# A change to a kernel

A Trainium2 kernel in raw Bass. Each change is traced through the code before it is run; then its result is given, and at the end why.

## The inputs

The reference program's inputs, by name, type and shape:

~~~text
x: float32 [3125, 64]
src: int32 [53125]
dst: int32 [53125]
edge_attr_8: float32 [53125, 8]
L0_gnn_Wq: float32 [64, 64]
L0_gnn_bq: float32 [64]
L0_gnn_Wk: float32 [64, 64]
L0_gnn_bk: float32 [64]
L0_gnn_Wv: float32 [64, 64]
L0_gnn_bv: float32 [64]
L0_gnn_Wo: float32 [64, 64]
L0_gnn_bo: float32 [64]
L1_gnn_W_P_w: float32 [64, 128]
L1_gnn_W_P_b: float32 [128]
L1_gnn_W_pos: float32 [1, 128]
L1_gnn_qT: float32 [2, 128, 128]
L1_gnn_kT: float32 [2, 128, 128]
L1_gnn_vT: float32 [2, 128, 128]
L1_gnn_ln_scale: float32 [2, 128]
L1_gnn_ln_bias: float32 [2, 128]
L1_gnn_inv_w: float32 [128, 64]
L1_gnn_inv_b: float32 [64]
~~~

## The kernel

This version passes the check below. Parts that the changes do not touch are left out, as marked.

~~~python
import itertools
from contextlib import ExitStack
import concourse.bass as bass
from concourse import mybir
P = 128
N = 3125
E = 53125
D0, H0 = 64, 8
DM, H1 = 128, 4
LAYERS = 2
NB = -(-N // P)
NPAD = NB * P
TG = 4
SLOTS = 4
RING = 10
# ... lines 16 to 18 left out
PB = 512 // VW0
NP = -(-NB // PB)
BIG = 1.0e38
CB = 4
EC = -(-E // P)
TAIL = E - (EC - 1) * P
EG = 4
NEG = EC // EG
# ... lines 27 to 30 left out
T = 440
NG = T // TG
# ... lines 33 to 35 left out
PC = EC // 4
STEPS = 3
CG = EC // EG
# ... lines 39 to 42 left out
C = -(-NB // CB)
OWN = [(c, range(c * CB, min(c * CB + CB, NB))) for c in range(C)]
FIRST = [OWN[C - 1]] + OWN[:C - 1]
assert NB % CB == 1 and N % P and ENDS[-1] == NEG and NPAD - N < P
assert T * P + P > E + NB * (P - 1) and T % BC == 0 and BC % TG == 0
assert EC % 4 == 0 and PC % EG == 0 and T * (LOW - 1) < 1 << 24 and NPAD * P < LOW * LOW and T <= 512
def turned_groups(g):
    per, first = 4 * (2 * NB + 1) // STEPS // 4, 4 * NG // 4
    at = lambda n: min(CG, max(0, (n - per) * CG // (first - per - 3)))
    return range(at(g), at(g + 1))
assert turned_groups(NG - 4).stop == CG and 4 <= INV * EG // 2
assert all(m // (PC // EG) < (g + 1) * STEPS // (2 * NB + 1) for g in range(NG) for m in turned_groups(g))
def build(nc, x, src, dst, edge_attr, wq, bq, wk, bk, wv, bv, wo, bo, wp, wpb, wpos, qT, kT, vT,
# ... lines 56 to 62 left out
    with ctx:
# ... lines 64 to 67 left out
        def sem(name):
            return ctx.enter_context(nc.semaphore(name))
# ... lines 70 to 75 left out
        kv1_d = [dram(f"kv1_{l}_d", [NPAD, 2 * DM]) for l in range(LAYERS)]
        ident = sb("ident", [P, P])
# ... lines 78 to 81 left out
        after = sb("after", [P, P])
# ... lines 83 to 87 left out
        rows0 = sb("rows0", [P, EC], i32)
# ... lines 89 to 91 left out
        tiles = sb("tiles", [P, T], i32)
        blk0, off0, blk1 = tiles[0:1, :], tiles[32:33, :], tiles[64:65, :]
        span0 = sb("span0", [1, HI], i32)
        lane1 = sb("lane1", [P, EC], f16)
        low1 = sb("low1", [P, EC], f16)
        high1 = sb("high1", [P, EC], f16)
# ... lines 98 to 103 stand in the diff
            at = [taken]
            def take(*shape, dt=f32):
                size = 1
                for n in shape:
                    size *= n
                words = size if dt in (f32, i32) else -(-size // 2)
# ... lines 110 to 120 left out
        src1, dst1 = take(EC, dt=i32), take(EC, dt=i32)
        digit_i = take(EC, dt=i32)
        khi, klo = take(EC, dt=f16), take(EC, dt=f16)
        keyc = take(EC)
# ... lines 125 to 141 left out
        step0 = take(NP - 1, T)[32:33]
        attr = work[:, P:P + EC * H0].rearrange("p (a b) -> p a b", a=EC)
        kvst = attr.rearrange("p a b -> p (a b)")[:, 0:NB * 2 * D0].rearrange("p (a b) -> p a b", a=NB)
        take = taker(arena, 0)
        hs_early, sq_early = take(NB, D0), take(NB, D0)
        take = taker(arena, FREE * TG * D0)
        blk_f = take(EC, dt=f16)
# ... lines 149 to 151 left out
        word_i = take(EC, dt=i32)
        A1 = take(NB, EC, dt=f16)
        M1 = take(NB, PC)
        place1 = take(EC, dt=i32)
        place_f = take(EC)
# ... lines 157 to 161 left out
        emb = take(NB, DM)
        res = take(NB, DM)
        embT = take(2, CB * P)
        stats = take(2, CB, 6)
        moments = take(NB, 2)
        qkv = take(NB, 3 * DM)
        hs, sq = take(NB, D0), take(NB, D0)
        more_kv = [take(TG, 2 * DM) for _ in range(RING - SLOTS)]
# ... lines 170 to 173 left out
        prod = take(2, TG, DM)
        vw = take(3, TG, DM)
        take = taker(work, 2 * TG * P)
        bwd = take(H0 + 1, T + 2)
        take = taker(work, 2 * TG * P + 4 * BC * P // 2 + 2 * TG * DM)
        vw0 = take(2, TG, VW0)
        take = taker(work, 2 * TG * P + 4 * BC * P // 2 + 2 * TG * DM)
        lanes = take(2 * INV, EG, P, dt=f16)
        xs = sb("xs", [P, NB, D0])
        mean = sb("mean", [P, NB])
        var = sb("var", [P, NB])
        W0 = sb("W0", [D0 + 1, 3 * D0])
        Wo = sb("Wo", [D0 + 1, D0])
        Wp = sb("Wp", [D0 + 2, DM])
        W1 = sb("W1", [P, LAYERS, 3, DM])
        lns = sb("lns", [P, LAYERS])
        lnb = sb("lnb", [P, LAYERS])
        lns_bc = sb("lns_bc", [P, DM])
        lnb_bc = sb("lnb_bc", [P, DM])
        invw = sb("invw", [P, D0])
        invb = sb("invb", [P, D0])
        eps = sb("eps", [P, 1])
        kv = sb("kv", [P, SLOTS, TG, 2 * DM])
        ring = [kv[:, n, :, :] for n in range(SLOTS)] + more_kv
        kv_flat = kv[:, :, :, :].rearrange("p a b c -> p (a b c)")
        hT = kv_flat[0:D0 + 2, 0:NPAD]
        near = SLOTS * TG * 2 * D0
        kv_near = kv_flat[:, 0:near].rearrange("p (a b c) -> p a b c", a=SLOTS, b=TG)
        take = taker(kv_flat, near)
        stairs = take(INV, EG, T, dt=f16)
        take = taker(kv_flat, near)
        turned = [take(T) for _ in range(4)]
        fwd = kv_flat[:, 0:(H0 + 1) * (T + 2)].rearrange("p (h t) -> p h t", h=H0 + 1)
        R = sb("R", [P, SLOTS, TG, P])
# ... lines 208 to 211 left out
        chunk_f, chunk_b = take(H0 + 1, NB), take(H0 + 1, NB)
        meets, whole = take(NB), take(NB)
        meets_h, whole_h = take(H0, NB), take(H0, NB)
        CH = NB * H0 // 2
# ... lines 216 to 218 left out
        red = sb("red", [P, 2, TG * H0])
        wts = sb("wts", [P, 3, TG, H1])
        rden = sb("rden", [P, NB, H0])
        PS = ctx.enter_context(nc.psum_tensor("PS", [P, 8 * 512], f32))
        banks = [PS[:, n * 512:(n + 1) * 512] for n in range(8)]
# ... lines 224 to 252 left out
        s_sc0 = sem("s_sc0")
# ... lines 254 to 266 left out
        s_stair = sem("s_stair")
        s_turn1 = sem("s_turn1")
        s_x = sem("s_x")
        s_w = sem("s_w")
        s_zero = sem("s_zero")
        s_var = sem("s_var")
# ... lines 273 to 278 stand in the diff
        s_tab0 = sem("s_tab0")
        s_t0 = sem("s_t0")
        s_t0s = sem("s_t0s")
        s_t0d = sem("s_t0d")
        s_gate = sem("s_gate")
        s_RT0 = sem("s_RT0")
# ... lines 285 to 301 left out
        s_sum0 = sem("s_sum0")
        s_o = sem("s_o")
        s_rows = sem("s_rows")
        s_xb = sem("s_xb")
        s_out = sem("s_out")
        s_S1 = sem("s_S1")
        s_seg1 = sem("s_seg1")
# ... lines 309 to 317 stand in the diff
        s_tab1 = sem("s_tab1")
        s_clear = sem("s_clear")
        s_dist1 = sem("s_dist1")
        s_R1 = sem("s_R1")
        s_RT1 = sem("s_RT1")
# ... lines 323 to 336 left out
        s_kv0 = sems("s_kv0_", SLOTS)
        s_kv1 = sems("s_kv1_", RING)
# ... lines 339 to 341 left out
        def vstep(ins):
            vcount[0] += 1
            ins.then_inc(s_v, 1)
            nc.vector.wait_ge(s_v, vcount[0])
# ... lines 346 to 349 left out
        def since(eng, semaphore, value):
            if value > 0:
                eng.wait_ge(semaphore, value)
# ... lines 353 to 361 left out
        def loads_sync(sp):
            most = (EC - 1) * P
            sp.wait_ge(s_tail, 1)
            for to, at in ((src1, src), (dst1, dst)):
                sp.dma_start(to[:, 0:EC - 1], at[0:most].rearrange("(p t) -> p t", p=P)).then_inc(s_ends, 16)
                sp.dma_start(to[0:TAIL, EC - 1:EC], at[most:E].rearrange("(p t) -> p t", t=1)
                             ).then_inc(s_ends, 16)
            load_x(sp)
            sp.dma_start(attr[:, 0:EC - 1, :], edge_attr[0:most].rearrange("(p t) h -> p t h", p=P)
                         ).then_inc(s_attr, 16)
            sp.dma_start(attr[0:TAIL, EC - 1, :], edge_attr[most:E]).then_inc(s_attr, 16)
# ... lines 373 to 375 left out
        def sorted_sync(sp):
            sp.wait_ge(s_sc0, 16 * EC)
            sp.wait_ge(s_tab0, 16 * C)
# ... lines 379 to 381 left out
        iota_h = iota16[:, 0:HI].unsqueeze(1).to_broadcast([P, EG, HI])
        iota_l = iota16[:, :].unsqueeze(1).to_broadcast([P, EG, P])
        def onehots(g, b):
            cols = slice(g * EG, g * EG + EG)
            nc.vector.tensor_tensor(A16[:, b, :, :], iota_h, khi[:, cols].unsqueeze(2).to_broadcast([P, EG, HI]),
                                    ALU.is_equal)
            nc.vector.tensor_tensor(B16[:, b, :, :], iota_l, klo[:, cols].unsqueeze(2).to_broadcast([P, EG, P]),
# ... lines 389 to 396 left out
        def payload_vector(dve):
# ... lines 398 to 400 left out
            nc.vector.tensor_copy(S0[:, 0:EC, 1:2].bitcast(i32), src1.unsqueeze(2)).then_inc(s_pay, 1)
        def sort_vector(dve):
# ... lines 403 to 409 left out
            nc.vector.tensor_tensor(seed, incl, cnt, ALU.subtract).then_inc(s_seed, 1)
# ... lines 411 to 452 left out
        def rows_vector(dve, q):
# ... lines 454 to 468 left out
            nc.vector.tensor_tensor(rows0[:, last - n:last], ln, at, ALU.add).then_inc(s_row, 1)
# ... lines 470 to 531 left out
        def payload_scalar(act):
# ... lines 533 to 535 left out
            nc.scalar.copy(S0[0:TAIL, EC - 1, 2:W0P], attr[0:TAIL, EC - 1, :]).then_inc(s_paya, 1)
            act.wait_ge(s_paya, 1)
        def sort_scalar(act):
# ... lines 539 to 544 left out
            def transposed(g, b):
                act.wait_ge(s_at, g + 1)
                nc.scalar.copy(AT[:, b, :, :], ATP).then_inc(s_ats, 1)
            def table(n, slot):
                act.wait_ge(s_h, n)
                nc.scalar.copy(Hs[:, slot, 0:P], H).then_inc(s_hs, 1)
# ... lines 551 to 565 left out
        def scatter0_gpsimd(gp, q):
            gp.wait_ge(s_row, q + 1)
            for c in range((ENDS[q] - SIZES[q]) * EG, ENDS[q] * EG):
                n = P if c < EC - 1 else TAIL
                gp.indirect_dma_start(
                    out=sorted_d, out_offset=bass.IndirectOffsetOnAxis(ap=rows0[0:n, c:c + 1], axis=0),
                    in_=S0[0:n, c, :], in_offset=None).then_inc(s_sc0, 16)
        def scatters_gpsimd(gp):
            gp.wait_ge(s_fill, 16)
            gp.wait_ge(s_pay, 1)
            gp.wait_ge(s_paya, 1)
# ... lines 577 to 607 left out
        def group_step(dve, k, n):
            cols = slice(k * PC, (k + 1) * PC)
            if n < NB:
# ... lines 611 to 614 left out
                nc.vector.tensor_tensor_scan(M1[:, n, :], ones1, A1[:, n, cols], base1[:, n:n + 1],
                                             ALU.mult, ALU.add).then_inc(s_scan1, 1)
            elif n < 2 * NB:
# ... lines 618 to 621 left out
                nc.vector.tensor_tensor(M1[:, b, :], M1[:, b, :], A1[:, b, cols], ALU.mult).then_inc(s_place1, 1)
# ... lines 623 to 658 left out
        def turned_vector(dve):
            dve.wait_ge(s_turn1, CG)
            sums, words = turned[0:2], turned[2:4]
            word, none, word_n = sums[0], words[0], words[1].bitcast(i32)
            for n in range(2):
                done = nc.vector.tensor_copy(sums[n], STAIRS[n])
            vstep(done)
            for n in range(2):
                nc.vector.tensor_tensor(words[n][:, 0:1], sums[n][:, 0:1], sums[n][:, T - 1:T], ALU.add)
                done = nc.vector.tensor_tensor(words[n][:, 1:T], sums[n][:, 1:T], sums[n][:, 0:T - 1], ALU.subtract)
            vstep(done)
            vstep(nc.vector.scalar_tensor_tensor(word, words[1], float(LOW), words[0], ALU.mult, ALU.add))
            vstep(nc.vector.tensor_scalar(none, word, 0.0, float(FAR), ALU.is_equal, ALU.mult))
            vstep(nc.vector.tensor_scalar(word, word, 0.5, -1.0, ALU.mult, ALU.add))
            vstep(nc.vector.tensor_scalar(word_n, word, 0.0, None, ALU.max))
            vstep(nc.vector.tensor_scalar(S1[:, :, 0:1], word_n.unsqueeze(2), P - 1, None, ALU.bitwise_and))
            vstep(nc.vector.tensor_tensor(S1[:, :, 0:1], S1[:, :, 0:1], none.unsqueeze(2), ALU.add))
            nc.vector.tensor_scalar(S1[:, :, 1:2], word_n.unsqueeze(2), 7, None,
# ... lines 677 to 692 left out
        def constants_gpsimd(gp):
            kw = dict(allow_small_or_imprecise_dtypes=True)
            nc.gpsimd.memset(src1[:, EC - 1:EC], NPAD)
            nc.gpsimd.memset(dst1[:, EC - 1:EC], NPAD).then_inc(s_tail, 1)
            nc.gpsimd.memset(xs[:, NB - 1:NB, :], 0.0).then_inc(s_zero, 1)
# ... lines 698 to 704 left out
        def constants_vector(dve):
# ... lines 706 to 709 left out
            nc.vector.tensor_scalar(ident[:, :], diff, 0.0, None, ALU.is_equal)
# ... lines 711 to 713 left out
            nc.vector.tensor_scalar(node[:, :], diff[:, 0:1], -1.0, None, ALU.mult)
            nc.vector.tensor_scalar(above[:, :], diff, 0.0, None, ALU.is_gt).then_inc(s_mask, 1)
            dve.wait_ge(s_mask, 1)
        def load_weights(sp):
# ... lines 718 to 722 left out
            for n, (m, v) in enumerate(((wq, bq), (wk, bk), (wv, bv))):
# ... lines 724 to 727 left out
            w(Wp[0:D0, :], wp)
            w(Wp[D0:D0 + 1, :], rowv(wpb))
            w(Wp[D0 + 1:D0 + 2, :], wpos)
            for l in range(LAYERS):
                for n, m in enumerate((qT, kT, vT)):
                    w(W1[:, l, n, :], m[l])
# ... lines 734 to 736 left out
            w(lnb_bc[:, :], ln_bias[0].partition_broadcast(P))
            w(invw[:, :], inv_w)
            w(invb[:, :], inv_b.partition_broadcast(P))
        wcount = [0]
        def load_x(sp):
            sp.wait_ge(s_zero, 1)
# ... lines 743 to 751 stand in the diff
                                          mean[:, :].unsqueeze(2).to_broadcast([P, NB, D0]), ALU.subtract))
# ... lines 753 to 779 stand in the diff
                since(pe, s_pjs, b - 3)
                nc.tensor.matmul(banks[b % 4][:, 0:3 * D0], hT[0:D0 + 1, b * P:(b + 1) * P], W0[:, :], start=True,
                                 stop=True).then_inc(s_pj, 1)
        def project0_scalar(act):
            for b in range(NB):
                act.wait_ge(s_pj, b + 1)
                nc.scalar.copy(q0[:, b, :], banks[b % 4][:, 0:D0])
                nc.scalar.copy(kvst[:, b, :], banks[b % 4][:, D0:3 * D0]).then_inc(s_pjs, 1)
        def tables0_sync(sp):
            for c, own in OWN:
# ... lines 790 to 792 left out
        def gather0_gpsimd(gp):
            gp.wait_ge(s_tab0, 16 * C)
            gp.wait_ge(s_head, 16)
            for g in range(NG):
                if g == HEAD:
                    gp.wait_ge(s_S, 16)
                since(gp, s_prod0, g - SLOTS + 1)
                since(gp, s_vc, g - SLOTS + 1)
                for j in range(TG):
                    t = g * TG + j
                    gp.indirect_dma_start(
                        out=kv_near[:, g % SLOTS, j, :], out_offset=None, in_=kv0_d,
                        in_offset=bass.IndirectOffsetOnAxis(ap=S0[:, t, 1:2].bitcast(i32), axis=0)
                    ).then_inc(s_kv0[g % SLOTS], 16)
        def seg0_vector(dve):
# ... lines 808 to 810 left out
            nc.vector.tensor_tensor(seg0[:, :], nodes, blk_bc, ALU.subtract).then_inc(s_seg0, 1)
# ... lines 812 to 815 left out
            nc.vector.tensor_scalar(gate0[:, 1:T], gate0[:, 1:T], 2 * BIG, -BIG, ALU.mult, ALU.add).then_inc(s_gate, 1)
            dve.wait_ge(s_t0, 1)
            nc.vector.tensor_copy(segT, banks[7][0:T // 4, :].rearrange("p (a e) -> p a e", a=4)).then_inc(s_t0s, 1)
        def seg_tensor(pe, seg, ready, turned):
            pe.wait_ge(ready, 1)
            n = T // 4
            for a in range(4):
                done = nc.tensor.transpose(banks[7][0:n, a * P:(a + 1) * P], seg[:, a * n:(a + 1) * n],
                                           ident[:, :])
            done.then_inc(turned, 1)
# ... lines 826 to 829 left out
        def spread0_sync(sp):
            for u in range(T // BC):
                since(sp, s_RT0, (u - 3) * (BC // TG))
                sp.dma_start(segb[:, u % 4, :], segT0_d[u * BC:(u + 1) * BC, :].rearrange("t e -> (t e)")
                             .partition_broadcast(P)).then_inc(s_segb0[u % 4], 16)
        def a_vector(dve):
            def one_hot_t(g):
                u = g // (BC // TG)
                dve.wait_ge(s_segb0[u % 4], 16 * (u // 4 + 1))
                since(dve, s_qe0, g - 1)
# ... lines 840 to 845 left out
            for g in range(NG):
                if g + 1 < NG:
                    one_hot_t(g + 1)
                dve.wait_ge(s_kv0[g % SLOTS], 16 * TG * (g // SLOTS + 1))
                dve.wait_ge(s_qe0, g + 1)
                since(dve, s_red0, g - 1)
                nc.vector.tensor_tensor(prod[:, g % 2, :, 0:D0], kv_near[:, g % SLOTS, :, 0:D0],
                                        banks[g % 2][:, 0:TG * D0].rearrange("p (j c) -> p j c", j=TG),
                                        ALU.mult).then_inc(s_prod0, 1)
                dve.wait_ge(s_prod0, g + 1)
                since(dve, s_lg0, g - 1)
                nc.vector.tensor_reduce(red[:, g % 2, :].rearrange("p (j h) -> p j h", j=TG),
                                        prod[:, g % 2, :, 0:D0].rearrange("p j (h d) -> p j h d", h=H0),
# ... lines 859 to 861 left out
                nc.vector.scalar_tensor_tensor(
                    at, red[:, g % 2, :].rearrange("p (j h) -> p j h", j=TG), (D0 // H0) ** -0.5, at,
                    ALU.mult, ALU.add).then_inc(s_lg0, 1)
# ... lines 865 to 889 left out
        def a_scalar(act):
            for g in range(NG):
                act.wait_ge(s_kv0[g % SLOTS], 16 * TG * (g // SLOTS + 1))
                nc.scalar.copy(values[:, g * TG:(g + 1) * TG, :], kv_near[:, g % SLOTS, :, D0:2 * D0]).then_inc(s_vc, 1)
# ... lines 894 to 908 left out
        def max_vector(dve):
            dve.wait_ge(s_vc, NG)
            dve.wait_ge(s_gate, 1)
            dve.wait_ge(s_lg0, NG)
# ... lines 913 to 931 left out
            nc.vector.tensor_copy(meets_h, meets.unsqueeze(1).to_broadcast([P, H0, NB])).then_inc(s_link, 1)
# ... lines 933 to 952 left out
            into = banks[5][:, 0:2 * NB * H0].rearrange("p (k h b) -> p k h b", k=2, h=H0)
            for b in range(NB):
                at = fwd[:, 0:H0, ds(places0[b] + 1, 1)]
                vlag(nc.vector.tensor_tensor(at, at, into[:, 0, :, b:b + 1], ALU.max))
                at = bwd[:, 0:H0, ds(places0[b + 1], 1)]
# ... lines 958 to 960 left out
            vstep(nc.vector.tensor_tensor(fwd[:, 0:H0, 1:T + 1], fwd[:, 0:H0, 1:T + 1],
                                          bwd[:, 0:H0, 1:T + 1], ALU.max))
            nc.vector.tensor_tensor(LGT, LGT, fwd[:, 0:H0, 1:T + 1], ALU.subtract).then_inc(s_shift, 1)
        def max_tensor(pe):
            pe.wait_ge(s_ends_l, 1)
            nc.tensor.matmul(banks[6][:, 0:NB], after[:, :], chunk_f[:, H0, :], start=True,
                             stop=True).then_inc(s_line, 1)
            def turn(bank, pair):
                for n, rows_h in enumerate(pair):
                    flat = rows_h[:, 0:H0, :].rearrange("p h b -> p (h b)")
                    for k in range(2):
                        done = nc.tensor.transpose(bank[0:CH, (n * 2 + k) * P:(n * 2 + k + 1) * P],
                                                   flat[:, k * CH:(k + 1) * CH], ident[:, :])
                return done
            turn(banks[7], (chunk_f, chunk_b)).then_inc(s_turn, 1)
            pe.wait_ge(s_link, 1)
            turn(banks[4], (whole_h, meets_h)).then_inc(s_turn, 1)
            pe.wait_ge(s_carry, 1)
            for k in range(2):
                for a in range(2):
                    done = nc.tensor.transpose(banks[5][:, (k * 2 + a) * CH:(k * 2 + a + 1) * CH], carry[:, k, a, :],
                                               ident[0:CH, 0:CH])
            done.then_inc(s_carries, 1)
        def max_scalar(act):
            for n in range(2):
                act.wait_ge(s_turn, n + 1)
                nc.scalar.copy(lines[:, 2 * n:2 * n + 2, :, :],
# ... lines 988 to 993 left out
        def b_vector(dve):
            dve.wait_ge(s_ex, 1)
            vstep(nc.vector.memset(vw0[:, :, :, D0 + H0:VW0], 0.0))
            for g in range(NG):
                since(dve, s_sum0, g - SLOTS + 1)
                for j in range(TG):
                    t = g * TG + j
                    done = nc.vector.tensor_scalar(R[:, g % SLOTS, j, :], iota[:, :], seg0[:, t:t + 1], None,
                                                   ALU.is_equal)
                done.then_inc(s_R0, 1)
                since(dve, s_sum0, g - 1)
                nc.vector.tensor_tensor(
                    vw0[:, g % 2, :, 0:D0].rearrange("p j (h d) -> p j h d", h=H0),
                    values[:, g * TG:(g + 1) * TG, :].rearrange("p j (h d) -> p j h d", h=H0),
                    S0[:, g * TG:(g + 1) * TG, 2:W0P].unsqueeze(3).to_broadcast([P, TG, H0, D0 // H0]),
                    ALU.mult).then_inc(s_vw0, 1)
        def b_scalar(act):
            for g in range(NG):
                since(act, s_sum0, g - 1)
                nc.scalar.copy(vw0[:, g % 2, :, D0:D0 + H0], S0[:, g * TG:(g + 1) * TG, 2:W0P]).then_inc(s_wb, 1)
        def b_tensor(pe):
            pe.wait_ge(s_clear0, 1)
            for g in range(NG):
                places = load_tensor(off0, g, NP * 512 - VW0)
                pe.wait_ge(s_R0, g + 1)
                pe.wait_ge(s_vw0, g + 1)
                pe.wait_ge(s_wb, g + 1)
                for j in range(TG):
                    done = nc.tensor.matmul(PS[:, ds(places[j], VW0)], R[:, g % SLOTS, j, :], vw0[:, g % 2, j, :],
                                            start=False, stop=True, skip_group_check=True)
                done.then_inc(s_sum0, 1)
# ... lines 1025 to 1058 stand in the diff
            dve.wait_ge(s_t1, 1)
            nc.vector.tensor_copy(segT, banks[7][0:T // 4, :].rearrange("p (a e) -> p a e", a=4)).then_inc(s_t1s, 1)
        def seg1_sync(sp):
            sp.wait_ge(s_t1s, 1)
            sp.dma_start(segT1_d.rearrange("(a p) e -> p a e", a=4), segT).then_inc(s_t1d, 16)
            sp.wait_ge(s_t1d, 16)
# ... lines 1065 to 1071 left out
        def tables1_sync(sp, l):
            ready = l * NB
            for c, own in (FIRST if l else OWN):
                ready += len(own)
                sp.wait_ge(s_qkv, ready)
                sp.dma_start(kv1_d[l][own[0] * P:(own[-1] + 1) * P].rearrange("(b p) c -> p b c", p=P),
# ... lines 1078 to 1122 stand in the diff
        DEN = PS[:, NB * DM:NB * (DM + H1)]
        def clear_vector(dve, l):
            dve.wait_ge(s_qkv, (l + 1) * NB)
            for n in range(7):
                done = nc.vector.memset(banks[n], 0.0)
            done.then_inc(s_clear, 1)
        def gather1_gpsimd(gp, l):
            if l == 0:
                gp.wait_ge(s_S1, 1)
            gp.wait_ge(s_tab1, 16 * C * (l + 1))
            for g in range(NG):
                n = l * NG + g
                s = n % RING
                since(gp, s_vw1, n - RING + 1)
                for j in range(TG):
                    t = g * TG + j
                    gp.indirect_dma_start(
                        out=ring[s][:, j, :], out_offset=None, in_=kv1_d[l],
                        in_offset=bass.IndirectOffsetOnAxis(ap=S1[:, t, 1:2], axis=0)).then_inc(s_kv1[s], 16)
        def c_vector(dve, l):
            def one_hot_t(g):
                n = l * NG + g
                if g % (BC // TG) == 0:
                    u = n // (BC // TG)
                    dve.wait_ge(s_segb1[u % 4], 16 * (u // 4 + 1))
                since(dve, s_qe1, n - 1)
# ... lines 1149 to 1151 left out
            def logits(g):
                n = l * NG + g
                s = n % RING
                dve.wait_ge(s_kv1[s], 16 * TG * (n // RING + 1))
                dve.wait_ge(s_qe1, n + 1)
                nc.vector.tensor_tensor(prod[:, g % 2, :, :], ring[s][:, :, 0:DM],
                                        banks[7].rearrange("p (j c) -> p j c", j=TG),
                                        ALU.mult).then_inc(s_prod1, 1)
                dve.wait_ge(s_prod1, n + 1)
                since(dve, s_exp1, n - 1)
# ... lines 1162 to 1167 left out
            def weigh(g):
                n = l * NG + g
                s = n % RING
                dve.wait_ge(s_exp1, n + 1)
                since(dve, s_sum1, n - 2)
                nc.vector.tensor_tensor(
                    vw[:, n % 3, :, :].rearrange("p j (h d) -> p j h d", h=H1),
                    ring[s][:, :, DM:2 * DM].rearrange("p j (h d) -> p j h d", h=H1),
                    wts[:, n % 3, :, :].unsqueeze(3).to_broadcast([P, TG, H1, DM // H1]),
                    ALU.mult).then_inc(s_vw1, 1)
            one_hot_t(0)
            for g in range(NG):
                if g + 1 < NG:
                    one_hot_t(g + 1)
                if g < NG - 1:
# ... lines 1183 to 1185 left out
            logits(NG - 1)
            weigh(NG - 1)
        def c_scalar(act, l):
            def one_hot(g):
                n = l * NG + g
                s = n % SLOTS
                since(act, s_sum1, n - SLOTS + 1)
# ... lines 1193 to 1198 left out
                nc.scalar.activation(R[:, s, :, :], R[:, s, :, :], ACT.Relu, scale=-1.0,
# ... lines 1200 to 1203 left out
            for g in range(NG):
                n = l * NG + g
                if g + 1 < NG:
                    one_hot(g + 1)
                act.wait_ge(s_clip1, n + 1)
                since(act, s_sum1, n - 2)
                nc.scalar.activation(wts[:, n % 3, :, :].rearrange("p j h -> p (j h)"),
                                     red[:, g % 2, 0:TG * H1], ACT.Exp).then_inc(s_exp1, 1)
        def c_tensor(pe, l):
# ... lines 1213 to 1226 left out
            def sums(g):
# ... lines 1228 to 1246 left out
        def post_vector(dve, l):
            last = l == LAYERS - 1
            def residual(i, c, own):
                lo, hi = own[0], own[-1] + 1
                nc.vector.tensor_tensor(
                    res[:, lo:hi, :].rearrange("p b (h d) -> p b h d", h=H1),
                    NUM[:, lo:hi, :].rearrange("p b (h d) -> p b h d", h=H1),
                    rden1_h[:, lo:hi, :].unsqueeze(3).to_broadcast([P, hi - lo, H1, DM // H1]),
                    ALU.mult).then_inc(s_num, 1)
                dve.wait_ge(s_num, l * C + i + 1)
                vstep(nc.vector.tensor_tensor(res[:, lo:hi, :], res[:, lo:hi, :], emb[:, lo:hi, :], ALU.add))
                for b in own:
                    done = nc.vector.bn_stats(stats[:, i % 2, b - lo, :], res[:, b, :])
                vstep(done)
                for b in own:
                    done = nc.vector.bn_aggr(moments[:, b, :], stats[:, i % 2, b - lo, :])
                done.then_inc(s_var1, 1)
            def norm(i, c, own):
                lo, hi = own[0], own[-1] + 1
                dve.wait_ge(s_std1, l * C + i + 1)
                vstep(nc.vector.reciprocal(var[:, lo:hi], var[:, lo:hi]))
                for b in own:
                    done = nc.vector.tensor_scalar(res[:, b, :], res[:, b, :], moments[:, b, 0:1], var[:, b:b + 1],
                                                   ALU.subtract, ALU.mult)
                done.then_inc(s_y, 1)
            def output(i, c, own):
                lo, hi = own[0], own[-1] + 1
                dve.wait_ge(s_fin, i + 1)
                nc.vector.tensor_tensor(xs[:, lo:hi, :], xs[:, lo:hi, :],
                                        banks[6 + i % 2][:, 0:(hi - lo) * D0].rearrange("p (b c) -> p b c", c=D0),
                                        ALU.add).then_inc(s_add, 1)
            dve.wait_ge(s_sum1, (l + 1) * NG)
            vstep(nc.vector.tensor_scalar(rden1, DEN, 1e-8, None, ALU.add))
            vstep(nc.vector.reciprocal(rden1, rden1))
            for t in range(C + 2):
                for lag, fn in enumerate((residual, norm, output)):
                    if 0 <= t - lag < C and (last or fn is not output):
                        fn(t - lag, *FIRST[t - lag])
            if not last:
                for c, own in OWN:
                    lo, hi = own[0], own[-1] + 1
                    to = [P, hi - lo, DM]
                    dve.wait_ge(s_y, C)
                    vstep(nc.vector.tensor_tensor(emb[:, lo:hi, :], res[:, lo:hi, :],
                                                  lns_bc[:, :].unsqueeze(1).to_broadcast(to), ALU.mult))
                    vstep(nc.vector.tensor_tensor(emb[:, lo:hi, :], emb[:, lo:hi, :],
                                                  lnb_bc[:, :].unsqueeze(1).to_broadcast(to), ALU.add))
        def post_scalar(act, l):
            def std(i, c, own):
                lo, hi = own[0], own[-1] + 1
                act.wait_ge(s_var1, l * C + i + 1)
                nc.scalar.activation(var[:, lo:hi], moments[:, lo:hi, 1], ACT.Sqrt,
                                     bias=eps[:, 0:1]).then_inc(s_std1, 1)
            def features(i, c, own):
                w = len(own) * P
                act.wait_ge(s_yT, l * C + i + 1)
                if i >= 2:
                    done = sum(len(FIRST[m][1]) for m in range(i - 1))
                    if l < LAYERS - 1:
                        act.wait_ge(s_pq, (l + 1) * NB + done)
                    else:
                        act.wait_ge(s_fin, i - 1)
                nc.scalar.activation(embT[:, i % 2, 0:w], banks[c][:, 0:w], ACT.Identity,
                                     bias=lnb[:, l:l + 1], scale=lns[:, l:l + 1]).then_inc(s_eTs, 1)
                if i + 2 < C:
                    std(i + 2, *FIRST[i + 2])
                if l < LAYERS - 1:
                    before = sum(len(FIRST[m][1]) for m in range(i))
                    for m, b in enumerate(own):
                        n = (l + 1) * NB + before + m
                        act.wait_ge(s_pq, n + 1)
                        nc.scalar.copy(qkv[:, b, :], banks[6 + n % 2][:, 0:3 * DM]).then_inc(s_qkv, 1)
            for i in range(2):
                std(i, *FIRST[i])
            for i in range(C):
                features(i, *FIRST[i])
        def post_tensor(pe, l):
            def turn(i, c, own):
                pe.wait_ge(s_y, l * C + i + 1)
                for b in own:
                    done = nc.tensor.transpose(banks[c][:, (b % CB) * P:(b % CB + 1) * P], res[:, b, :],
# ... lines 1328 to 1334 stand in the diff
                        n = (l + 1) * NB + before + m
                        since(pe, s_qkv, n - 1)
                        nc.tensor.matmul(banks[6 + n % 2][:, 0:3 * DM],
                                         embT[:, i % 2, (b % CB) * P:(b % CB + 1) * P],
                                         W1[:, l + 1, :, :].rearrange("p a n -> p (a n)"), start=True,
                                         stop=True).then_inc(s_pq, 1)
                else:
                    since(pe, s_add, i - 1)
                    for b in own:
                        done = nc.tensor.matmul(banks[6 + i % 2][:, (b % CB) * D0:(b % CB + 1) * D0],
                                                embT[:, i % 2, (b % CB) * P:(b % CB + 1) * P], invw[:, :],
                                                start=True, stop=True)
                    done.then_inc(s_fin, 1)
            for i in range(C + 1):
                if i < C:
                    turn(i, *FIRST[i])
                if i > 0:
                    project(i - 1, *FIRST[i - 1])
        block = ctx.enter_context(nc.Block())
        @block.sync
        def _(sp):
# ... lines 1356 to 1366 left out
            for i, (c, own) in enumerate(FIRST):
                sp.wait_ge(s_add, i + 1)
                lo, hi = own[0] * P, min((own[-1] + 1) * P, N)
                if hi % P:
                    sp.dma_start(out[lo:hi], xs[0:hi - lo, own[0], :]).then_inc(s_out, 16)
                else:
                    sp.dma_start(out[lo:hi].rearrange("(b p) c -> p b c", p=P),
                                 xs[:, own[0]:own[-1] + 1, :]).then_inc(s_out, 16)
            sp.wait_ge(s_out, 16 * C)
        @block.gpsimd
        def _(gp):
            constants_gpsimd(gp)
            scatters_gpsimd(gp)
            gather0_gpsimd(gp)
            ones_gpsimd(gp)
            for l in range(LAYERS):
                gather1_gpsimd(gp, l)
        @block.vector
        def _(dve):
            constants_vector(dve)
# ... lines 1387 to 1405 stand in the diff
                dve.wait_ge(s_xb, 1)
                post_vector(dve, l)
        @block.scalar
# ... lines 1409 to 1424 stand in the diff
        @block.tensor
        def _(pe):
# ... lines 1427 to 1446 stand in the diff
_INS = ['x', 'src', 'dst', 'edge_attr_8', 'L0_gnn_Wq', 'L0_gnn_bq', 'L0_gnn_Wk', 'L0_gnn_bk', 'L0_gnn_Wv',
        'L0_gnn_bv', 'L0_gnn_Wo', 'L0_gnn_bo', 'L1_gnn_W_P_w', 'L1_gnn_W_P_b', 'L1_gnn_W_pos',
        'L1_gnn_qT', 'L1_gnn_kT', 'L1_gnn_vT', 'L1_gnn_ln_scale', 'L1_gnn_ln_bias', 'L1_gnn_inv_w',
        'L1_gnn_inv_b']
def kernel(**inputs):
# ... lines 1452 to 1466 left out
~~~

## The check

Each version is built for the chip and then run in the instruction-level simulator with its race detector on. The run must end, and the outputs must be finite and agree with the reference within bounds. A version can fail by a data race, a semaphore race, a deadlock, NaN or inf, wrong values, a read of memory that it has not written, or a refusal by the build. The simulator fills memory that was never written with NaN and refuses most reads of bytes that still belong to an earlier tile. The race detector takes semaphore waits and drains, with what follows from them, as order. Queue order serves between TensorE's matmuls and transposes, except in the row-tile case below; on another engine it does not order a compute instruction's write after an earlier compute instruction's read, whatever the distance. It also counts as data races, when nothing orders them, two engines on one PSUM bank and 32-partition quadrant, reads included; two matmuls from different row tiles of one tiling mode into one bank and quadrant; and two Pool instructions in which different Q7 cores both read or both write the same 16 partitions, the cores being counted from each operand's start partition. A wait on an engine's compute instruction covers its earlier compute instructions. Most reads of SBUF or PSUM bytes last written under another tensor's name are refused, padding included.

## Change 1, to the kernel above

~~~diff
--- before.py
+++ after.py
@@ -98,6 +98,8 @@
         back1 = sb("back1", [P, EC])
         S1 = sb("S1", [P, T, 2], i32)
         seg1 = gate0[:, 0:T]
+        WpT = S1[:, :, :].rearrange("p t w -> p (t w)").bitcast(f32)[:, 0:D0 + 2]
+        WF = rows0[:, :].bitcast(f32)[0:D0 + 2, 0:3 * DM]
         arena = sb("arena", [P, T * D0 + 256])
         work = sb("work", [P, 5632])
         def taker(tensor, taken):
@@ -273,6 +275,11 @@
         s_std = sem("s_std")
         s_hn = sem("s_hn")
         s_tp = sem("s_tp")
+        s_y0 = sem("s_y0")
+        s_ts2 = sem("s_ts2")
+        s_tp2 = sem("s_tp2")
+        s_folds = sem("s_folds")
+        s_fold = sem("s_fold")
         s_ts = sem("s_ts")
         s_pj = sem("s_pj")
         s_pjs = sem("s_pjs")
@@ -309,9 +316,7 @@
         s_t1 = sem("s_t1")
         s_t1s = sem("s_t1s")
         s_t1d = sem("s_t1d")
-        s_eT = sem("s_eT")
         s_eTs = sem("s_eTs")
-        s_en = sem("s_en")
         s_emb = sem("s_emb")
         s_pq = sem("s_pq")
         s_qkv = sem("s_qkv")
@@ -743,9 +748,8 @@
             full = (NB - 1) * P
             sp.dma_start(xs[:, 0:NB - 1, :], x[0:full].rearrange("(b p) c -> p b c", p=P)).then_inc(s_x, 16)
             sp.dma_start(xs[0:N - full, NB - 1, :], x[full:N]).then_inc(s_x, 16)
-        def norm_vector(dve, n, dev_h, dev_sq):
-            if n == 0:
-                vstep(nc.vector.memset(hT[D0:D0 + 2, :], 1.0))
+        def norm_vector(dve, dev_h, dev_sq):
+            vstep(nc.vector.memset(hT[D0:D0 + 2, :], 1.0))
             vstep(nc.vector.tensor_reduce(mean[:, :], xs[:, :, :], AX.X, ALU.add))
             vstep(nc.vector.tensor_scalar(mean[:, :], mean[:, :], 1.0 / D0, None, ALU.mult))
             vstep(nc.vector.tensor_tensor(dev_h, xs[:, :, :],
@@ -753,27 +757,27 @@
             vstep(nc.vector.tensor_tensor(dev_sq, dev_h, dev_h, ALU.mult))
             vstep(nc.vector.tensor_reduce(var[:, :], dev_sq, AX.X, ALU.add))
             nc.vector.tensor_scalar(var[:, :], var[:, :], 1.0 / D0, 1e-5, ALU.mult, ALU.add).then_inc(s_var, 1)
-            dve.wait_ge(s_std, n + 1)
+            dve.wait_ge(s_std, 1)
             vstep(nc.vector.reciprocal(var[:, :], var[:, :]))
             vstep(nc.vector.tensor_tensor(dev_h, dev_h,
                                           var[:, :].unsqueeze(2).to_broadcast([P, NB, D0]), ALU.mult))
             nc.vector.tensor_scalar(dev_h, dev_h, 0.0, None, ALU.max).then_inc(s_hn, 1)
-        def norm_scalar(act, n):
-            act.wait_ge(s_var, n + 1)
+        def norm_scalar(act):
+            act.wait_ge(s_var, 1)
             nc.scalar.activation(var[:, :], var[:, :], ACT.Sqrt).then_inc(s_std, 1)
-        def turned_scalar(act, n):
+        def turned_scalar(act):
             for c, own in OWN:
-                act.wait_ge(s_tp, n * C + c + 1)
+                act.wait_ge(s_tp, c + 1)
                 nc.scalar.copy(hT[0:D0, c * CB * P:(own[-1] + 1) * P],
                                banks[c][0:D0, 0:len(own) * P]).then_inc(s_ts, 1)
-        def turned_tensor(pe, n, rows_h):
-            pe.wait_ge(s_hn, n + 1)
+        def turned_tensor(pe, rows_h):
+            pe.wait_ge(s_hn, 1)
             for c, own in OWN:
                 for b in own:
                     done = nc.tensor.transpose(banks[c][0:D0, (b % CB) * P:(b % CB + 1) * P], rows_h[:, b, :],
                                                ident[:, :])
                 done.then_inc(s_tp, 1)
-            pe.wait_ge(s_ts, (n + 1) * C)
+            pe.wait_ge(s_ts, C)
         def project0_tensor(pe):
             pe.wait_ge(s_w, wcount[0])
             for b in range(NB):
@@ -1025,34 +1029,119 @@
         PARTS = [(banks[n][:, 0:(min(n * PB + PB, NB) - n * PB) * VW0].rearrange("p (b c) -> p b c", c=VW0),
                   n * PB, min(n * PB + PB, NB)) for n in range(NP)]
         def out0_vector(dve):
-            dve.wait_ge(s_sum0, NG)
-            for sums, lo, hi in PARTS:
-                done = nc.vector.tensor_scalar(rden[:, lo:hi, :], sums[:, :, D0:D0 + H0], 1e-16, None, ALU.add)
-            vstep(done)
-            flat = rden[:, :, :].rearrange("p b h -> p (b h)")
-            vstep(nc.vector.reciprocal(flat, flat))
-            for sums, lo, hi in PARTS:
-                done = nc.vector.tensor_tensor(
+            def part(n):
+                sums, lo, hi = PARTS[n]
+                flat = rden[:, lo:hi, :].rearrange("p b h -> p (b h)")
+                vstep(nc.vector.tensor_scalar(rden[:, lo:hi, :], sums[:, :, D0:D0 + H0], 1e-16, None, ALU.add))
+                vstep(nc.vector.reciprocal(flat, flat))
+                nc.vector.tensor_tensor(
                     hs[:, lo:hi, :].rearrange("p b (h d) -> p b h d", h=H0),
                     sums[:, :, 0:D0].rearrange("p b (h d) -> p b h d", h=H0),
-                    rden[:, lo:hi, :].unsqueeze(3).to_broadcast([P, hi - lo, H0, D0 // H0]), ALU.mult)
-            done.then_inc(s_hn, 1)
-            for g in range(4):
-                lo, hi = g * 7, min(g * 7 + 7, NB)
-                dve.wait_ge(s_o, g + 1)
-                vstep(nc.vector.tensor_tensor(
-                    xs[:, lo:hi, :], xs[:, lo:hi, :],
-                    banks[g][:, 0:(hi - lo) * D0].rearrange("p (b c) -> p b c", c=D0), ALU.add))
+                    rden[:, lo:hi, :].unsqueeze(3).to_broadcast([P, hi - lo, H0, D0 // H0]),
+                    ALU.mult).then_inc(s_hn, 1)
+            def moments0(c, own):
+                lo, hi = own[0], own[-1] + 1
+                dve.wait_ge(s_o, c + 1)
+                vstep(nc.vector.tensor_tensor(xs[:, lo:hi, :], xs[:, lo:hi, :],
+                                              banks[c][:, 0:(hi - lo) * D0].rearrange("p (b c) -> p b c", c=D0),
+                                              ALU.add))
+                for b in own:
+                    done = nc.vector.bn_stats(stats[:, c % 2, b - lo, :], xs[:, b, :])
+                vstep(done)
+                for b in own:
+                    done = nc.vector.bn_aggr(moments[:, b, :], stats[:, c % 2, b - lo, :])
+                vstep(done)
+                nc.vector.tensor_scalar(var[:, lo:hi], moments[:, lo:hi, 1], 1e-5, None, ALU.add).then_inc(s_var, 1)
+            def scaled(c, own):
+                lo, hi = own[0], own[-1] + 1
+                dve.wait_ge(s_std, c + 2)
+                vstep(nc.vector.reciprocal(var[:, lo:hi], var[:, lo:hi]))
+                for b in own:
+                    done = nc.vector.tensor_scalar(hs[:, b, :], xs[:, b, :], moments[:, b, 0:1], var[:, b:b + 1],
+                                                   ALU.subtract, ALU.mult)
+                done.then_inc(s_y0, 1)
+            dve.wait_ge(s_sum0, NG)
+            for t in range(C + 2):
+                if t < NP:
+                    part(t)
+                if 0 <= t - 1 < C:
+                    moments0(*OWN[t - 1])
+                if t >= 2:
+                    scaled(*OWN[t - 2])
+        def out0_scalar(act):
+            def turned(c, own):
+                act.wait_ge(s_tp, C + c + 1)
+                nc.scalar.copy(hT[0:D0, c * CB * P:(own[-1] + 1) * P],
+                               banks[c][0:D0, 0:len(own) * P]).then_inc(s_ts, 1)
+            def deviation(c, own):
+                lo, hi = own[0], own[-1] + 1
+                act.wait_ge(s_var, c + 2)
+                nc.scalar.activation(var[:, lo:hi], var[:, lo:hi], ACT.Sqrt).then_inc(s_std, 1)
+            def clipped(c, own):
+                act.wait_ge(s_tp2, c + 1)
+                nc.scalar.activation(hT[0:D0, c * CB * P:(own[-1] + 1) * P], banks[c][0:D0, 0:len(own) * P],
+                                     ACT.Relu).then_inc(s_ts2, 1)
+            def projected(c, own):
+                for b in own:
+                    act.wait_ge(s_pq, b + 1)
+                    nc.scalar.copy(qkv[:, b, :], banks[c if b % 2 else 7][:, 0:3 * DM]).then_inc(s_qkv, 1)
+            for t in range(C + 3):
+                if t < C:
+                    turned(*OWN[t])
+                if 0 <= t - 2 < C:
+                    clipped(*OWN[t - 2])
+                if t >= 3:
+                    c, own = OWN[t - 3]
+                    projected(c, own[0:2])
+                if 0 <= t - 1 < C:
+                    deviation(*OWN[t - 1])
+                if t >= 3:
+                    projected(c, own[2:])
         def ones_gpsimd(gp):
             gp.wait_ge(s_shift, 1)
             nc.gpsimd.memset(hT[D0:D0 + 2, :], 1.0).then_inc(s_rows, 1)
-        def out_tensor(pe):
-            pe.wait_ge(s_rows, 1)
-            for g in range(4):
-                for b in range(g * 7, min(g * 7 + 7, NB)):
-                    done = nc.tensor.matmul(banks[g][:, (b % 7) * D0:(b % 7 + 1) * D0],
+        def out0_tensor(pe):
+            def turn(c, own):
+                pe.wait_ge(s_hn, min(c, NP - 1) + 2)
+                for b in own:
+                    done = nc.tensor.transpose(banks[c][0:D0, (b % CB) * P:(b % CB + 1) * P], hs[:, b, :],
+                                               ident[:, :])
+                done.then_inc(s_tp, 1)
+            def mix(c, own):
+                pe.wait_ge(s_ts, C + c + 1)
+                for b in own:
+                    done = nc.tensor.matmul(banks[c][:, (b % CB) * D0:(b % CB + 1) * D0],
                                             hT[0:D0 + 1, b * P:(b + 1) * P], Wo[:, :], start=True, stop=True)
                 done.then_inc(s_o, 1)
+            def turn2(c, own):
+                pe.wait_ge(s_y0, c + 1)
+                for b in own:
+                    done = nc.tensor.transpose(banks[c][0:D0, (b % CB) * P:(b % CB + 1) * P], hs[:, b, :],
+                                               ident[:, :])
+                done.then_inc(s_tp2, 1)
+            def project(c, own):
+                pe.wait_ge(s_ts2, c + 1)
+                for b in own:
+                    since(pe, s_qkv, b - 1)
+                    nc.tensor.matmul(banks[c if b % 2 else 7][:, 0:3 * DM], hT[:, b * P:(b + 1) * P], WF[:, :],
+                                     start=True, stop=True).then_inc(s_pq, 1)
+            pe.wait_ge(s_rows, 1)
+            for t in range(C + 3):
+                for lag, fn in enumerate((turn, mix, turn2, project)):
+                    if 0 <= t - lag < C:
+                        fn(*OWN[t - lag])
+        def fold_tensor(pe):
+            nc.tensor.transpose(banks[0][:, 0:D0 + 2], Wp[:, :], ident[0:D0 + 2, 0:D0 + 2]).then_inc(s_fold, 1)
+            pe.wait_ge(s_folds, 1)
+            nc.tensor.matmul(banks[1][0:D0 + 2, 0:3 * DM], WpT, W1[:, 0, :, :].rearrange("p a n -> p (a n)"),
+                             start=True, stop=True).then_inc(s_fold, 1)
+            pe.wait_ge(s_folds, 2)
+        def fold_scalar(act):
+            act.wait_ge(s_fold, 1)
+            nc.scalar.copy(WpT, banks[0][:, 0:D0 + 2]).then_inc(s_folds, 1)
+            act.wait_ge(s_fold, 2)
+            act.wait_ge(s_sc0, 16 * EC)
+            nc.scalar.copy(WF, banks[1][0:D0 + 2, 0:3 * DM]).then_inc(s_folds, 1)
         def seg1_vector(dve):
             dve.wait_ge(s_S1, 1)
             nc.vector.tensor_copy(seg1, S1[:, :, 0:1].rearrange("p t w -> p (t w)")).then_inc(s_seg1, 1)
@@ -1078,45 +1167,15 @@
                              qkv[:, own[0]:own[-1] + 1, DM:3 * DM]).then_inc(s_tab1, 16)
         def embed_tensor(pe):
             for c, own in OWN:
-                w = len(own) * P
-                lo = c * CB * P
-                since(pe, s_eTs, c - 1)
-                nc.tensor.matmul(banks[c % 2][:, 0:w], Wp[:, :], hT[:, lo:lo + w], start=True,
-                                 stop=True).then_inc(s_eT, 1)
-                since(pe, s_en, c - 1)
                 for b in own:
-                    done = nc.tensor.matmul(banks[2 + c % 2][:, (b % CB) * DM:(b % CB + 1) * DM],
+                    done = nc.tensor.matmul(banks[c][:, (b % CB) * DM:(b % CB + 1) * DM],
                                             hT[:, b * P:(b + 1) * P], Wp[:, :], start=True, stop=True)
                 done.then_inc(s_emb, 1)
-                project1_tensor(pe, 0, c, own)
-        def project1_tensor(pe, l, c, own):
-            pe.wait_ge(s_eTs, l * C + c + 1)
-            for b in own:
-                n = l * NB + b
-                since(pe, s_qkv, n - 1)
-                nc.tensor.matmul(banks[6 + n % 2][:, 0:3 * DM],
-                                 embT[:, c % 2, (b % CB) * P:(b % CB + 1) * P],
-                                 W1[:, l, :, :].rearrange("p a n -> p (a n)"), start=True,
-                                 stop=True).then_inc(s_pq, 1)
-        def project1_scalar(act, l, c, own):
-            for b in own:
-                n = l * NB + b
-                act.wait_ge(s_pq, n + 1)
-                nc.scalar.copy(qkv[:, b, :], banks[6 + n % 2][:, 0:3 * DM]).then_inc(s_qkv, 1)
-        def embed_scalar(act):
-            for c, own in OWN:
-                w = len(own) * P
-                act.wait_ge(s_eT, c + 1)
-                if c >= 2:
-                    act.wait_ge(s_pq, OWN[c - 2][1][-1] + 1)
-                nc.scalar.copy(embT[:, c % 2, 0:w], banks[c % 2][:, 0:w]).then_inc(s_eTs, 1)
-                project1_scalar(act, 0, c, own)
         def embed_vector(dve):
             for c, own in OWN:
                 dve.wait_ge(s_emb, c + 1)
                 nc.vector.tensor_copy(emb[:, own[0]:own[-1] + 1, :],
-                                      banks[2 + c % 2][:, 0:len(own) * DM].rearrange("p (b c) -> p b c", c=DM)
-                                      ).then_inc(s_en, 1)
+                                      banks[c][:, 0:len(own) * DM].rearrange("p (b c) -> p b c", c=DM))
         NUM = PS[:, 0:NB * DM].rearrange("p (b c) -> p b c", c=DM)
         rden1 = rden[:, :, :].rearrange("p b h -> p (b h)")[:, 0:NB * H1]
         rden1_h = rden1.rearrange("p (b h) -> p b h", h=H1)
@@ -1328,7 +1387,7 @@
                                                ident[:, :])
                 done.then_inc(s_yT, 1)
             def project(i, c, own):
-                pe.wait_ge(s_eTs, (l + 1) * C + i + 1)
+                pe.wait_ge(s_eTs, l * C + i + 1)
                 if l < LAYERS - 1:
                     before = sum(len(FIRST[m][1]) for m in range(i))
                     for m, b in enumerate(own):
@@ -1387,19 +1446,19 @@
             keys_vector(dve)
             sort_vector(dve)
             dve.wait_ge(s_x, 32)
-            norm_vector(dve, 0, hs_early, sq_early)
+            norm_vector(dve, hs_early, sq_early)
             group_vector(dve)
             seg0_vector(dve)
             a_vector(dve)
             max_vector(dve)
             b_vector(dve)
             out0_vector(dve)
-            norm_vector(dve, 1, hs, sq)
             dve.wait_ge(s_w, wcount[0])
+            dve.wait_ge(s_y0, C)
             nc.vector.tensor_tensor(xs[:, :, :], xs[:, :, :], invb[:, :].unsqueeze(1).to_broadcast([P, NB, D0]),
                                     ALU.add).then_inc(s_xb, 1)
+            seg1_vector(dve)
             embed_vector(dve)
-            seg1_vector(dve)
             for l in range(LAYERS):
                 clear_vector(dve, l)
                 c_vector(dve, l)
@@ -1409,16 +1468,14 @@
         def _(act):
             payload_scalar(act)
             sort_scalar(act)
-            norm_scalar(act, 0)
-            turned_scalar(act, 0)
+            norm_scalar(act)
+            turned_scalar(act)
             project0_scalar(act)
+            fold_scalar(act)
             a_scalar(act)
             max_scalar(act)
             b_scalar(act)
-            turned_scalar(act, 1)
-            norm_scalar(act, 1)
-            turned_scalar(act, 2)
-            embed_scalar(act)
+            out0_scalar(act)
             for l in range(LAYERS):
                 c_scalar(act, l)
                 post_scalar(act, l)
@@ -1427,20 +1484,19 @@
             pe.wait_ge(s_mask, 1)
             pe.wait_ge(s_zero, 2)
             sort_tensor(pe)
-            turned_tensor(pe, 0, hs_early)
+            turned_tensor(pe, hs_early)
             project0_tensor(pe)
             pe.wait_ge(s_pjs, NB)
             group_tensor(pe)
             seg_tensor(pe, seg0, s_seg0, s_t0)
+            fold_tensor(pe)
             a_tensor(pe)
             max_tensor(pe)
             b_tensor(pe)
-            turned_tensor(pe, 1, hs)
-            out_tensor(pe)
-            turned_tensor(pe, 2, hs)
-            embed_tensor(pe)
+            out0_tensor(pe)
             pe.wait_ge(s_qkv, NB)
             seg_tensor(pe, seg1, s_seg1, s_t1)
+            embed_tensor(pe)
             for l in range(LAYERS):
                 c_tensor(pe, l)
                 post_tensor(pe, l)
~~~

### Trace

1. The diff, in order.
- Views: `WpT` on S1's first 66 columns, `WF` on rows0[0:66, 0:384].
- Semaphores: s_y0, s_ts2, s_tp2, s_folds and s_fold added; s_eT and s_en removed.
- `norm_*` and `turned_*` lose their pass index.
- `out0_vector/scalar/tensor`: a pipeline by chunk c over banks[c] and bank 7, hT, hs, qkv, xs, stats, moments, var.
- `fold_tensor/scalar`: banks 0 and 1, WpT, WF.
- `embed_tensor` and `embed_vector` shrink to Wp matmuls into banks[c]; `embed_scalar` and `project1_*` go.
- `project` in post waits at `l * C + i + 1`.
- Engine streams: the fold comes before phase a; seg1 now precedes embed on PE and DVE.

2. Sizes. N = 3125 gives NB = 25, NPAD = 3200, C = 7 with a last chunk of one block. E = 53125 gives EC = 416, so rows0 has 416 columns and 384 fit. S1 flat is 880 words, and 66 fit. The matmul `banks[1][0:D0 + 2, 0:3 * DM]` has K = 128, M = 66, N = 384 fp32, inside one bank. Shapes are legal.

3. Is WpT or WF overwritten or read too soon? ACT writes WpT after s_fold 1; PE reads it after s_folds 1. DVE's S1 writes in `turned_vector` follow `dve.wait_ge(s_turn1, CG)`. `turned_groups(g)` places that work in phase a, whose PE instructions come after the fold, so the wait would cover the fold matmul. WF replaces the scatter's row numbers; `act.wait_ge(s_sc0, 16 * EC)` is the full total, so all indirect DMAs have finished. PE waits for s_folds 2 before a_tensor, and WF is read much later. W1 and Wp are covered by `pe.wait_ge(s_w, wcount[0])`.

4. Fold banks. Bank 0 and bank 1 were last read by ACT in project0 (`pe.wait_ge(s_pjs, NB)`) or by the group phase. seg_tensor's wait on s_seg0 covers DVE up to seg0. A gate0 instruction comes after seg0, and its operands are in omitted lines; whether it reads PSUM is not shown, so nothing rests on it.

5. Could the fold hang? ACT waits for scatters on the Pool stream, which precede gather0 and need s_row, s_pay and s_paya from DVE and earlier ACT work. The printed lines show no dependence of the scatters on a_scalar or a_tensor. No cycle is found.

6. The out0 pipeline at t = 0: DVE part(0) raises s_hn to 2; PE `turn(0)` waits for `min(0, NP - 1) + 2` = 2. ACT copies bank 0 to hT (s_ts 8); PE `mix(0)` waits for C + 1 = 8. At t = 1 DVE moments0(0) waits for s_o 1, s_var becomes 2, ACT deviation(0) waits for 2 and s_std becomes 2. At t = 2 scaled(0) waits for 2 and s_y0 becomes 1; PE turn2(0) follows. At t = 3 project(0) starts after s_ts2 1.
For b = 0..3 the banks are 7, 0, 7, 0; `since(pe, s_qkv, b - 1)` makes b = 2 wait for one copy, that of b = 0, and b = 3 for that of b = 1. ACT splits the copies around deviation(2), whose s_var 4 needs mix(2), which PE issues at t = 3 ahead of project(0). No cycle there. At the end t = 9, project(6) uses only block 24, even, bank 7.

7. Bank reuse in out0. In banks[c]: DVE part, PE turn, ACT copy, PE mix, DVE add, PE turn2, ACT Relu, PE project; each hand-over has its semaphore (s_hn, s_tp, s_ts, s_o, s_y0, s_tp2, s_ts2). hs is rewritten by scaled after s_o, hence after the first transpose. hT is rewritten by clipped after turn2, hence after mix read it. These hold.

8. Counts left by removed code: s_eTs no longer gets 7 from embed, and the post wait drops by C accordingly. s_pq and s_qkv still total 25 after out0, so post's `(l + 1) * NB` remains right.

9. The moved block: embed. PE now runs
`out0_tensor(pe)`, `pe.wait_ge(s_qkv, NB)`, `seg_tensor(pe, seg1, ...)`, `embed_tensor(pe)`.
embed_tensor reads `hT[:, b * P:(b + 1) * P]` for all 25 blocks. hT is `kv_flat[0:D0 + 2, 0:NPAD]`, columns 0..3199 of kv. Who writes kv next?
`ring = [kv[:, n, :, :] for n in range(SLOTS)] + more_kv`: slots 0..3 cover flat columns 0..4095, 1024 each. gather1 at g = 0..3 writes `ring[s][:, j, :]`, so its first four groups cover all of hT.

10. What holds gather1 back? For l = 0: `gp.wait_ge(s_S1, 1)`, true early; `gp.wait_ge(s_tab1, 16 * C)`; `since(gp, s_vw1, n - RING + 1)`, nothing until n = 10. s_tab1 comes from tables1_sync, which waits for `s_qkv` up to 25 and then for the table DMAs. s_qkv 25 comes from ACT's last copy of project(6). That orders every project read of hT, but embed_tensor is issued after PE itself saw s_qkv 25.

11. Was it ordered before? The removed embed_tensor ran its Wp matmuls for chunk c and then `project1_tensor(pe, 0, c, own)`, whose s_pq led to s_qkv. A wait on s_qkv 25 therefore covered every hT read. The deletion and move lose that chain.

12. Does another route exist from embed_tensor to Pool? Its only increment is s_emb, waited on by embed_vector on DVE. DVE then does clear_vector (s_clear) and c_vector; the first s_vw1 wait in gather1 is at n = 10, after slots 0..3 were written. The seg1 route through s_t1 and s_t1s is raised before embed's matmuls. Part of the sync block is omitted, but the s_tab1 increments printed wait only for s_qkv; no printed line makes SP or Pool wait for s_emb. The gather into slot 0 and the matmul on `hT[:, 0:128]` are thus unordered.

13. Remaining places. embed's banks[c], c = 0..6, were last read by ACT copies covered by s_qkv 25, and by DVE earlier. seg1's bank 7 is free after the same wait. clear_vector memsets banks after embed_vector's copies on DVE; the writes target PSUM those copies read, and no wait stands between the last copy and the memset of its bank except s_qkv, which is already true. embed_vector also lost its s_en increment. Queue order does not order a write after an earlier read on DVE under the check, so banks 0..6 look like a second unordered pair.

14. Weighing: both findings are data races. The DVE copies of banks[c] followed at once by memsets lack any wait, and the gathers into kv lack any link to embed's hT reads. No hang or illegal operand precedes them. The forecast is a data race report, with the kv/hT overlap or the bank clearing named first.

Verdict before the run: it fails with a data race (chance of passing: 6 in 100).

### Result

The version failed with a data race.

~~~text
RaceCondition: Single-core race (core 0)
WRITE(kv) without proper synchronization with prior op READ(kv) which is PE instruction #3766, but this WRITE is only synchronized with PE instructions through #3761. The current op is SDMA packets on SWDGE queue 0 (qPoolDynamic) engines 0,1,2,3,4,5,6,7,8,9,10,11,12,13,14,15 (#856 on engine 0).
Prior Instruction I-34220 :  PE Matmult out=[dt.float32@PS_set:[[4096, 128], [1, 128]]] in=[dt.float32@Wp_set:[[128, 66], [1, 128]], dt.float32@kv_set:[[4096, 66], [1, 128]]] start_tensor_calc=True stop_tensor_calc=True tile_size=(128, 128) tile_position=(0, 0) 
Current Instruction I-3311 :  PL DMACopy out=[dt.float32@kv_set:[[4096, 128], [1, 256]]] in=[dt.float32@kv1_0_d_set:[[256, 3200], [1, 256]], dt.int32@S1_set+1:[[880, 128], [1, 1]], R[Pool_last_index_3309]] queue=qPoolDynamic mode=Copy oob_is_err=True cce_op=AluOpType.bypass single_packet=False ant_dge_precooked=False  update:S[s_kv1_0]+=16
~~~

## Trying a fix

Step 12 found it: PE #3766 is embed_tensor's first `hT` read, after four seg1 transposes; the Pool gather into `kv` is ordered only through #3761, the last project matmul. Pool needs `s_emb` at C. Step 13's bank reads also need completion before clear_vector's memsets.

~~~diff
--- before.py
+++ after.py
@@ -1175,6 +1175,7 @@
             for c, own in OWN:
                 dve.wait_ge(s_emb, c + 1)
-                nc.vector.tensor_copy(emb[:, own[0]:own[-1] + 1, :],
-                                      banks[c][:, 0:len(own) * DM].rearrange("p (b c) -> p b c", c=DM))
+                done = nc.vector.tensor_copy(emb[:, own[0]:own[-1] + 1, :],
+                                             banks[c][:, 0:len(own) * DM].rearrange("p (b c) -> p b c", c=DM))
+            vstep(done)
         NUM = PS[:, 0:NB * DM].rearrange("p (b c) -> p b c", c=DM)
         rden1 = rden[:, :, :].rearrange("p b h -> p (b h)")[:, 0:NB * H1]
@@ -1188,4 +1189,5 @@
         def gather1_gpsimd(gp, l):
             if l == 0:
+                gp.wait_ge(s_emb, C)
                 gp.wait_ge(s_S1, 1)
             gp.wait_ge(s_tab1, 16 * C * (l + 1))
~~~

The last of C = 7 `s_emb` increments follows every `hT` read, and PE reaches it without any layer-1 gather, so no wait cycle appears. The final `vstep` completes all seven bank copies before `clear_vector`. The remaining risk is in phases the stopped run never reached: left-out lines of c_tensor or the seg1 path may have relied on the old order. The printed counts for `s_eTs`, `s_pq` and `s_qkv` agree, so a pass is likely. Chance of passing: 85 in 100.

The patched version passed the check.

The run confirms that both hunks together pass; neither was tested alone, and the patched version was not run on a chip. The wait cures the overlap rather than hiding it. It is coarser than the data needs: ring slot 0 covers blocks 0 to 7, for which `s_emb` at 2 would do. The gathers of n = 0 to 2 are held longer than their data needs. Waits per slot, at 2, 4, 6 and 7, were another way to mend it, which was not run.

## Why change 1 failed

The deciding rule is the check's: semaphore waits and drains, with what follows from them, are what orders the Pool queue's gather after an earlier read on PE. Before change 1, each chunk's Wp matmuls preceded its `project1_tensor`, so `s_qkv` covered these reads. The Trainium skill's big-picture page calls unsynced concurrent access to the same memory a real hazard, so a chip could read gathered rows as `hT`.

The trace in hindsight. Steps 9 to 12 decided it. Steps 9, 11 and 12 hold, and step 10 holds but for the slip named below.

Step 13 has one slip: banks "c = 0..6, were last read by ACT copies". Block 24 is even and goes to bank 7, so bank 6 was last read by the Relu in `clipped`; the wait on `s_qkv` 25 still covers it. Two smaller slips change nothing: step 6 lists `mix(0)` under t = 0, but at lag 1 PE issues it at t = 1; and step 10 has `tables1_sync` wait for the table DMAs, which it only issues, their completion being counted on `s_tab1`.

The second fault of step 13, the copies into `emb` before the `clear_vector` memsets, was never reported by a run. The patched version adds `vstep(done)` there, so whether it would be reported alone is not run. Before the change, `seg1_vector` after `embed_vector` supplied a wait on `s_t1` that covered those copies. Steps 3, 4 and 5 rested partly on left-out lines.

To carry over. When a reader is moved behind the semaphore that used to cover it, find every later writer of its buffer's aliases, ring slots included, and check that the writer's wait still follows the moved read.
